# A change to a kernel

A Trainium2 kernel in Tile for eight cores. Each change is traced through the code before it is run; then its result is given, and at the end why.

## The inputs

From the reference program:

~~~python
kernel_name = 'mk_cond_resid_d1_seqx_r2_b8e4bc'
_drawn_inputs = setup_float32
def setup_float32(seed: int=0):
    np.random.seed(seed)
    _w = jnp.asarray
    def _rec_inputs():
        import jax
        import jax.numpy as jnp
        _rk = jax.random.key(0)
        x = 7.22e-05 + 1 * jax.random.normal(jax.random.fold_in(_rk, 1), (128, 128, 512), jnp.float32)
        _lenS = 128 - jax.random.randint(jax.random.fold_in(_rk, 7), (128,), 0, max(1, 128 // 4) + 1, jnp.int32)
        _lenS2 = 128 - jax.random.randint(jax.random.fold_in(_rk, 8), (128,), 0, max(1, 128 // 4) + 1, jnp.int32)
        cond_8 = jax.random.uniform(jax.random.fold_in(_rk, 11), (128, 8), jnp.float32, 0.0, 0.999837)
        return (x, cond_8)
    x, cond_8 = _rec_inputs()
    def _L0_cond_setup():
        import jax, jax.numpy as jnp
        import numpy as np
        key = jax.random.key(0)
        k1, k2, k3, k4, k5 = jax.random.split(key, 5)
        B, N, T, O, G = (32, 128, 512, 512, 8)
        x = jax.random.normal(k1, (B, N, T), dtype=jnp.float32)
        y = jax.random.uniform(k2, (B, G), dtype=jnp.float32)
        weight = jax.random.normal(k3, (G, O, T), dtype=jnp.float32) * (1.0 / np.sqrt(T))
        mask = jax.random.uniform(k4, (O, T), dtype=jnp.float32)
        bias = jax.random.normal(k5, (O,), dtype=jnp.float32)
        return {'x': x, 'y': y, 'weight': weight, 'mask': mask, 'bias': bias}
    _L0_cond_all = _L0_cond_setup()
    _L0_cond_in = {k: v for k, v in _L0_cond_all.items() if k in ('weight', 'mask', 'bias')}
    del _L0_cond_all
    return {'x': x, 'cond_8': cond_8, 'L0_cond_weight': _L0_cond_in['weight'], 'L0_cond_mask': _L0_cond_in['mask'], 'L0_cond_bias': _L0_cond_in['bias']}
def setup_float32(seed=0):
    import zlib
    import numpy as np
    out = dict(_drawn_inputs(seed))
    spreads = {}
    factors = {}
    for name, (base, spread) in spreads.items():
        noise = np.random.default_rng([zlib.crc32(name.encode()), seed]).standard_normal(out[name].shape)
        drawn = base * np.exp(spread * noise) if base else spread * noise
        out[name] = jnp.asarray(drawn.astype(out[name].dtype))
    for name, factor in factors.items():
        out[name] = (out[name] * factor).astype(out[name].dtype)
    return out
def setup_inputs():
    return {k: jnp.asarray(v).astype(jnp.bfloat16) for k, v in setup_float32(0).items()}
~~~

## The kernel

This version passes the check below.

~~~python
import numpy as np
import ml_dtypes
from concourse import mybir
from concourse.libnrt import get_dma_mask_from_physical
from concourse.replica_groups import CoreAddress, logical_to_physical_core_id
BF = mybir.dt.bfloat16
F32 = mybir.dt.float32
MULT = mybir.AluOpType.mult
ADD = mybir.AluOpType.add
PE, ACT, DVE, POOL, SP = (
    mybir.EngineType.PE,
    mybir.EngineType.Activation,
    mybir.EngineType.DVE,
    mybir.EngineType.Pool,
    mybir.EngineType.SP,
)
def input_shard_spec():
    return {
        "x": (("core_a", "core_b", "hbm"), None, None),
        "cond_8": (("core_a", "core_b", "hbm"), None),
    }
def _phys(arm, rank):
    return logical_to_physical_core_id(arm.logical - arm.logical % 8 + rank, arm.node_id_4)
def _consts():
    c = np.zeros((128, 144), np.float32)
    c[:, :128] = np.eye(128)
    for p in range(128):
        c[p, 128 + p // 8] = 1.0
    return c.astype(ml_dtypes.bfloat16)
def kernel(tc, ins, outs):
    nc = tc.nc
    x, y, w = ins["x"], ins["cond_8"], ins["L0_cond_weight"]
    mask, bias, out = ins["L0_cond_mask"], ins["L0_cond_bias"], outs[0]
    cdram = nc.inline_tensor(_consts(), name="consts")
    with (
        tc.sbuf_pool(name="keep", bufs=1) as keep,
        tc.sbuf_pool(name="wbp", bufs=5) as wbp,
        tc.psum_pool(name="pf", bufs=4) as pf,
        tc.psum_pool(name="po", bufs=3) as po,
        tc.psum_pool(name="pt", bufs=1) as pt,
    ):
        recv = keep.tile([128, 7, 8, 1024], BF, name="recv")
        cst = keep.tile([128, 144], BF, name="cst")
        ysb = keep.tile([16, 8], BF, name="ysb")
        brow = keep.tile([1, 512], BF, name="brow")
        ones = keep.tile([1, 128], BF, name="ones")
        yrep = keep.tile([16, 16, 8], BF, name="yrep")
        ybd = keep.tile([128, 16, 16], BF, name="ybd")
        bsb = keep.tile([128, 512], BF, name="bsb")
        xs = [[keep.tile([128, 4, 256], BF, name=f"x{u}{h}") for h in range(2)] for u in range(4)]
        xt = [keep.tile([128, 4, 4, 128], BF, name=f"xt{u}") for u in range(4)]
        wq = [keep.tile([128, 8, 512], BF, name=f"w{q}") for q in range(4)]
        mt = [keep.tile([128, 4, 128], BF, name=f"mt{q}") for q in range(4)]
        ident, delta = cst[:, :128], cst[:, 128:144]
        mraw = [keep.tile([128, 2, 512], BF, name=f"mr{h}") for h in range(2)]
        groups = [
            [[1], [2], [4], [5], [6], [3], [7]],
            [[1], [2, 4], [3, 5], [6, 7]],
            [[1], [4], [2], [5], [3], [6], [7]],
            [[1], [4], [2, 5], [3], [6, 7]],
            [[1], [4], [2, 5], [3], [6, 7]],
            [[1], [4, 2, 5], [3], [6, 7]],
            [[1], [4, 2, 5], [3], [6, 7]],
            [[1], [4, 2, 5], [3], [6, 7]],
            [[1], [4, 2, 5, 3], [6, 7]],
        ]
        shared = [recv[:], wq[2][:], wq[3][:], mraw[1][:]]
        with (
            tc.manual_schedule(engines={PE, ACT, DVE, POOL, SP}),
            tc.collective(replica_groups=[list(range(8))], shared_outs=shared, sems=3 + sum(len(g) for g in groups)) as cc,
        ):
            def load_x(u, b0=0, b1=4, queue=nc.sync, hs=(0, 1)):
                for h in hs:
                    queue.dma_start(
                        out=xs[u][h][:, b0:b1, :],
                        in_=x[4 * u + b0 : 4 * u + b1, :, 256 * h : 256 * h + 256].rearrange("b n o -> n b o"),
                    )
            def load_m(h, queue=nc.sync):
                queue.dma_start(
                    out=mraw[h][:], in_=mask[256 * h : 256 * h + 256, :].rearrange("(s p) t -> p s t", p=128)
                )
            def load_w(q, c0=0, c1=8, queue=nc.sync):
                queue.dma_start(
                    out=wq[q][:, c0:c1, :].rearrange("p c t -> p (c t)"),
                    in_=w[:, 128 * q : 128 * q + 128, :].rearrange("g (j c) t -> j g c t", c=8)[:, :, c0:c1, :]
                    .rearrange("j g c t -> j g (c t)"),
                )
            def push(arm, out_ap, in_ap, sem):
                root = _phys(arm, 0)
                cc.remote_dma(
                    out_ap,
                    in_ap,
                    remote_sem=sem,
                    pid=CoreAddress.from_physical(root).pnc,
                    routing_id=arm.pa.rid,
                    dma_engine_mask=get_dma_mask_from_physical(arm.pa.phys, root),
                )
            def engines(arm, rank):
                return bin(get_dma_mask_from_physical(_phys(arm, rank), _phys(arm, 0))).count("1")
            def weights():
                return wbp.tile([128, 4, 4, 128], BF, name="wb")
            def bank():
                return pf.tile([128, 512], F32, name="fp")
            nc.gpsimd.memset(ones[:], 1.0)
            load_w(0, 0, 4)
            nc.sync.dma_start(out=cst[:], in_=cdram[:])
            nc.sync.dma_start(out=ysb[:], in_=y[:])
            load_m(0)
            nc.sync.dma_start(out=brow[:], in_=bias[:].unsqueeze(0))
            load_x(0, 0, 2)
            load_w(0, 4, 8)
            load_w(1, 0, 6)
            load_w(1, 6, 8)
            load_x(0, 2, 4)
            load_x(1)
            load_x(2)
            load_x(3, 0, 2, hs=(0,))
            zero = weights()
            nc.vector.memset(zero[:, 0], 0.0)
            wp = bank()
            for _ in range(9):
                nc.tensor.matmul(
                    wp[:],
                    zero[:, 0, 0, :],
                    zero[:, 0].rearrange("p b o -> p (b o)"),
                    start=True,
                    stop=True,
                    skip_group_check=True,
                )
            yp = po.tile([128, 512], F32, name="op")
            nc.vector.tensor_copy(yrep[:], ysb[:].unsqueeze(1).to_broadcast([16, 16, 8]))
            nc.tensor.matmul(
                yp[:, :16], yrep[:].rearrange("b j g -> b (j g)"), ident[:16, :16], start=True, stop=True
            )
            nc.vector.tensor_tensor(
                out=ybd[:],
                in0=yp[:, :16].unsqueeze(2).to_broadcast([128, 16, 16]),
                in1=delta.unsqueeze(1).to_broadcast([128, 16, 16]),
                op=MULT,
            )
            def mask_t(h):
                p = pt.tile([128, 1024], BF, name="tp")
                for s in range(2):
                    for t in range(4):
                        nc.tensor.transpose(
                            p[:, (4 * s + t) * 128 : (4 * s + t) * 128 + 128],
                            mraw[h][:, s, 128 * t : 128 * t + 128],
                            ident,
                        )
                for s in range(2):
                    nc.scalar.copy(mt[2 * h + s][:].rearrange("p t o -> p (t o)"), p[:, 512 * s : 512 * s + 512])
            def mask_tail(s):
                p = po.tile([128, 512], F32, name="op")
                for t in range(4):
                    nc.tensor.matmul(
                        p[:, 128 * t : 128 * t + 128],
                        mraw[1][:, s, 128 * t : 128 * t + 128],
                        ident,
                        start=True,
                        stop=True,
                        skip_group_check=True,
                    )
                nc.scalar.copy(mt[2 + s][:].rearrange("p t o -> p (t o)"), p[:])
            def bias_rows():
                p = po.tile([128, 512], F32, name="op")
                nc.tensor.matmul(p[:], ones[:], brow[:], start=True, stop=True)
                nc.vector.tensor_copy(bsb[:], p[:])
            def x_t(u, pairs=(0, 1)):
                for pair in pairs:
                    p = pt.tile([128, 1024], BF, name="tp")
                    for t in range(4):
                        for bb in range(2):
                            nc.tensor.transpose(
                                p[:, (2 * t + bb) * 128 : (2 * t + bb) * 128 + 128],
                                xs[u][t // 2][:, 2 * pair + bb, 128 * (t % 2) : 128 * (t % 2) + 128],
                                ident,
                            )
                    nc.scalar.copy(
                        xt[u][:, :, 2 * pair : 2 * pair + 2, :],
                        p[:].rearrange("p (t b n) -> p t b n", t=4, b=2),
                    )
            def add_bias(u, h, b0=0, b1=4):
                nc.gpsimd.tensor_tensor(
                    out=xs[u][h][:, b0:b1, :],
                    in0=xs[u][h][:, b0:b1, :],
                    in1=bsb[:, 256 * h : 256 * h + 256].unsqueeze(1).to_broadcast([128, b1 - b0, 256]),
                    op=ADD,
                )
            def form_mm(p, u, q, t, c0=0, c1=8):
                pv = p[:].rearrange("p (b j c) -> p c b j", b=4, c=8)
                for c in range(c0, c1):
                    nc.tensor.matmul(
                        pv[:, c],
                        wq[q][:, c, 128 * t : 128 * t + 128],
                        ybd[:, 4 * u : 4 * u + 4, :],
                        start=True,
                        stop=True,
                        skip_group_check=True,
                    )
            def form_out(ps, wb, q, b0=0, b1=4, ts=(0, 1, 2, 3), copied=(1, 3)):
                def parts(t):
                    return (
                        wb[:, t, b0:b1, :],
                        ps[t][:].rearrange("p (b o) -> p b o", b=4)[:, b0:b1, :],
                        mt[q][:, t, :].unsqueeze(1).to_broadcast([128, b1 - b0, 128]),
                    )
                for t in [t for t in ts if t in copied]:
                    dst, src, _ = parts(t)
                    nc.scalar.copy(dst, src)
                for t in [t for t in ts if t not in copied]:
                    dst, src, msk = parts(t)
                    nc.vector.tensor_tensor(out=dst, in0=src, in1=msk, op=MULT)
            def form_end(wb, q, b0=0, b1=4, copied=(1, 3)):
                ts = slice(copied[0], copied[-1] + 1, 1 + (copied == (1, 3)))
                nc.vector.tensor_tensor(
                    out=wb[:, ts, b0:b1, :],
                    in0=wb[:, ts, b0:b1, :],
                    in1=mt[q][:, ts, :].unsqueeze(2).to_broadcast([128, len(copied), b1 - b0, 128]),
                    op=MULT,
                )
            def main_mm(u, q, wb, b0=0, b1=4):
                p = po.tile([128, 512], F32, name="op")
                for b in range(b0, b1):
                    for i, t in enumerate((0, 2, 1, 3)):
                        nc.tensor.matmul(
                            p[:, 128 * b : 128 * b + 128],
                            xt[u][:, t, b, :],
                            wb[:, t, b, :],
                            start=i == 0,
                            stop=i == 3,
                            skip_group_check=True,
                        )
                return p
            def main_out(p, u, q, b0=0, b1=4):
                h, s = q // 2, q % 2
                xv = xs[u][h][:, b0:b1, 128 * s : 128 * s + 128]
                pv = p[:].rearrange("p (b o) -> p b o", b=4)[:, b0:b1, :]
                nc.vector.tensor_tensor(out=xv, in0=pv, in1=xv, op=ADD)
            def main(u, q, wb, b0=0, b1=4):
                main_out(main_mm(u, q, wb, b0, b1), u, q, b0, b1)
            sems = iter(cc.sems)
            msem = next(sems)
            wsem = {3: next(sems), 4: next(sems)}
            gsem = [[next(sems) for _ in g] for g in groups]
            chunks = []
            def slot(rank, u, h, b0, b1):
                return recv[:, rank - 1, 4 * h + u, 256 * b0 : 256 * b1]
            def store(queue, rank, u, h, b0, b1):
                first = 16 * rank + 4 * u
                queue.dma_start(
                    out=out[first + b0 : first + b1, :, 256 * h : 256 * h + 256].rearrange("b n o -> n b o"),
                    in_=slot(rank, u, h, b0, b1).rearrange("n (b o) -> n b o", o=256)
                    if rank
                    else xs[u][h][:, b0:b1, :],
                )
            def ship(u, h, b0=0, b1=4):
                i = len(chunks)
                chunks.append((u, h, b0, b1))
                for arm in tc.SwitchCoreId([POOL], n=128):
                    rank = arm.logical % 8
                    if rank:
                        src = xs[u][h][:, b0:b1, :].rearrange("n b o -> n (b o)")
                        mine = [s for g, s in zip(groups[i], gsem[i]) if rank in g]
                        push(arm, slot(rank, u, h, b0, b1), src, mine[0])
                        flat = [wq[q][:].rearrange("p c t -> p (c t)") for q in range(4)]
                        if i == 2:
                            load_m(1, queue=nc.gpsimd)
                        if i in (1, 2):
                            load_w(2, 4 * i - 4, 4 * i, queue=nc.gpsimd)
                        if i in (2, 3):
                            load_w(3, 4 * i - 8, 4 * i - 4, queue=nc.gpsimd)
                        if i == 3 and rank == 1:
                            push(arm, mraw[1][:], mraw[1][:], msem)
                        if i in (3, 4) and rank == 1:
                            push(arm, flat[i - 1], flat[i - 1], wsem[i])
                    else:
                        if i == 0:
                            cc.wait_entry_barrier(synchronizes=shared)
                        if i < 2:
                            store(nc.gpsimd, 0, u, h, b0, b1)
                        if i == 3:
                            cc.wait_inc(msem, engines(arm, 1), acquire=[mraw[1][:]])
                        if i in (3, 4):
                            cc.wait_inc(wsem[i], engines(arm, 1), acquire=[wq[i - 1][:]])
            def store_all():
                for arm in tc.SwitchCoreId([POOL, SP], n=128):
                    if arm.logical % 8:
                        continue
                    for i, (u, h, b0, b1) in enumerate(chunks):
                        for g, s in zip(groups[i], gsem[i]):
                            cc.wait_inc(
                                s,
                                sum(engines(arm, r) for r in g),
                                acquire=[slot(r, u, h, b0, b1) for r in g],
                            )
                        own = [0] * (i > 1)
                        for r in own * (1 - h) + [r for g in groups[i] for r in g] + own * h:
                            store(nc.sync, r, u, h, b0, b1)
            def copied(u, h):
                return (1, 2, 3) if h else (1, 3)
            def form_start(u, q):
                wb = weights()
                ps = {t: bank() for t in (0, 1)}
                for t in (0, 1):
                    form_mm(ps[t], u, q, t)
                nc.scalar.copy(wb[:, 1].rearrange("p b o -> p (b o)"), ps[1][:])
                return wb, ps
            def form_finish(u, q, wb, ps, ts):
                ps.update({t: bank() for t in (2, 3)})
                for t in (2, 3):
                    form_mm(ps[t], u, q, t)
                form_out(ps, wb, q, ts=ts, copied=copied(u, q // 2))
                form_end(wb, q, copied=copied(u, q // 2))
            mask_t(0)
            wa, wc = weights(), weights()
            ps = [bank() for _ in range(4)]
            for t in range(4):
                form_mm(ps[t], 0, 0, t, 0, 4)
            bias_rows()
            x_t(0, (0,))
            add_bias(0, 0, 0, 2)
            for t in range(4):
                form_mm(ps[t], 0, 0, t, 4, 8)
            form_out(ps, wa, 0)
            wb = weights()
            ps1 = {t: po.tile([128, 512], F32, name="op") for t in (0, 1, 2)}
            ps1[3] = bank()
            for t in range(4):
                form_mm(ps1[t], 1, 0, t)
            form_out(ps1, wb, 0, ts=(0, 1))
            form_end(wa, 0)
            form_out(ps1, wb, 0, ts=(2, 3))
            ps = [bank() for _ in range(4)]
            for t in range(4):
                form_mm(ps[t], 0, 1, t, 0, 6)
            for t in range(4):
                form_mm(ps[t], 0, 1, t, 6, 8)
            form_out(ps, wc, 1, 0, 2)
            form_end(wc, 1, 0, 2)
            main(0, 0, wa, 0, 2)
            x_t(0, (1,))
            add_bias(0, 0, 2, 4)
            form_out(ps, wc, 1, 2, 4, ts=(0,))
            nc.vector.memset(xs[3][0][:, 2, 0:2], 0.0)
            nc.vector.memset(xs[3][1][:, 0, 0:2], 0.0)
            main(0, 1, wc, 0, 2)
            load_x(3, 2, 4, hs=(0,))
            load_x(3, hs=(1,))
            ship(0, 0, 0, 2)
            form_out(ps, wc, 1, 2, 4, ts=(1, 2, 3))
            form_end(wc, 1, 2, 4)
            wb1 = weights()
            ps = {0: bank()}
            form_mm(ps[0], 1, 1, 0)
            x_t(1, (0,))
            add_bias(1, 0, 0, 2)
            ps[1] = bank()
            form_mm(ps[1], 1, 1, 1)
            form_end(wb, 0)
            form_out(ps, wb1, 1, ts=(0, 1))
            main(0, 0, wa, 2, 4)
            main(0, 1, wc, 2, 4)
            ship(0, 0, 2, 4)
            x_t(1, (1,))
            add_bias(1, 0, 2, 4)
            ps.update({t: bank() for t in (2, 3)})
            for t in (2, 3):
                form_mm(ps[t], 1, 1, t)
            form_end(wb1, 1, copied=(1,))
            form_out(ps, wb1, 1, ts=(2, 3), copied=())
            steps = [(u, h) for h in range(2) for u in range(4)][1:]
            for k, (u, h) in enumerate(steps):
                if k:
                    form_finish(u, 2 * h, wb, ps1, (0, 2, 3))
                    if not h:
                        x_t(u, (1,))
                        add_bias(u, 0, 2, 4)
                    wb1 = weights()
                    ps = [bank() for _ in range(4)]
                    for t in range(4):
                        form_mm(ps[t], u, 2 * h + 1, t)
                    form_out(ps, wb1, 2 * h + 1, copied=copied(u, h))
                    form_end(wb1, 2 * h + 1, copied=copied(u, h))
                if (u, h) == (3, 0):
                    mask_tail(0)
                if k:
                    main(u, 2 * h, wb)
                else:
                    main(u, 2 * h, wb, 0, 2)
                    x_t(2, (0,))
                    add_bias(2, 0, 0, 2)
                    main(u, 2 * h, wb, 2, 4)
                nxt = steps[k + 1] if k + 1 < len(steps) else None
                if 1 <= k <= 4:
                    add_bias(k - 1, 1)
                def prepare():
                    x_t(nxt[0], (0,))
                    add_bias(nxt[0], 0, 0, 2)
                if nxt and k:
                    if not nxt[1]:
                        prepare()
                    if k > 1:
                        wb, ps1 = form_start(nxt[0], 2 * nxt[1])
                if (u, h) == (3, 0):
                    mask_tail(1)
                for b in (0, 2):
                    main(u, 2 * h + 1, wb1, b, b + 2)
                ship(u, h)
                if k < 2:
                    wb, ps1 = form_start(nxt[0], 2 * nxt[1])
            store_all()
~~~

## The check

Each version is built for the chip and then run in the instruction-level simulator with its race detector on. The run must end, and the outputs must be finite and agree with the reference within bounds. A version can fail by a data race, a semaphore race, a deadlock, NaN or inf, wrong values, a read of memory that it has not written, or a refusal by the build. The simulator fills memory that was never written with NaN and refuses most reads of bytes that still belong to an earlier tile. Tile gives a tile its slot at its first write; tiles of one tag take their slots in the order in which the code first writes them, while other ready work may be reordered; a deadlock over slots is found when the kernel is built.

## Change 1, to the kernel above

~~~diff
--- before.py
+++ after.py
@@ -55,19 +55,16 @@
         mraw = [keep.tile([128, 2, 512], BF, name=f"mr{h}") for h in range(2)]
         groups = [
             [[1], [2], [4], [5], [6], [3], [7]],
-            [[1], [2, 4], [3, 5], [6, 7]],
+            [[1], [4], [2, 5], [3, 6], [7]],
             [[1], [4], [2], [5], [3], [6], [7]],
             [[1], [4], [2, 5], [3], [6, 7]],
             [[1], [4], [2, 5], [3], [6, 7]],
-            [[1], [4, 2, 5], [3], [6, 7]],
-            [[1], [4, 2, 5], [3], [6, 7]],
-            [[1], [4, 2, 5], [3], [6, 7]],
-            [[1], [4, 2, 5, 3], [6, 7]],
         ]
+        groups += groups[1:]
         shared = [recv[:], wq[2][:], wq[3][:], mraw[1][:]]
         with (
             tc.manual_schedule(engines={PE, ACT, DVE, POOL, SP}),
-            tc.collective(replica_groups=[list(range(8))], shared_outs=shared, sems=3 + sum(len(g) for g in groups)) as cc,
+            tc.collective(replica_groups=[list(range(8))], shared_outs=shared, sems=3 + sum(len(g) for g in groups[:5])) as cc,
         ):
             def load_x(u, b0=0, b1=4, queue=nc.sync, hs=(0, 1)):
                 for h in hs:
@@ -241,7 +238,8 @@
             sems = iter(cc.sems)
             msem = next(sems)
             wsem = {3: next(sems), 4: next(sems)}
-            gsem = [[next(sems) for _ in g] for g in groups]
+            gsem = [[next(sems) for _ in g] for g in groups[:5]]
+            gsem += gsem[1:]
             chunks = []
             def slot(rank, u, h, b0, b1):
                 return recv[:, rank - 1, 4 * h + u, 256 * b0 : 256 * b1]
~~~

### Trace

1. The diff, in order.
- `groups[1]` goes from `[[1], [2, 4], [3, 5], [6, 7]]` to `[[1], [4], [2, 5], [3, 6], [7]]`.
- The four literal rows for chunks 5 to 8 go; `groups += groups[1:]` appends rows 1 to 4 again.
- `sems=` now counts only `groups[:5]`.
- `gsem` draws semaphores for five rows, then `gsem += gsem[1:]` puts the same semaphore objects in rows 5 to 8. No tile, pool tag, PSUM bank or shape changes.

2. Do the lists have the right length? `groups` is 5 long, and the right side is evaluated as 4 rows before extension, giving 9; `gsem` likewise gives 9. `ship` runs for (0,0,0,2), (0,0,2,4) and then once for each of the 7 `steps`: indices 0 to 8. Every index exists.

3. Does the semaphore count match the draws? Rows 0 to 4 hold 7, 5, 7, 5 and 5 groups, 29 in all; with `msem` and the two in `wsem` that is 32. `sems=3 + 29` is 32, so `next(sems)` never runs dry. The earlier total was 3 + 7+4+7+5+5+4+4+4+3 = 46.

4. Is each rank still in exactly one group of a row? Row 1: 1, 4, 2, 5, 3, 6, 7. Rows 2, 3 and 4 also cover 1 to 7. So `mine[0]` exists for each sender, and `store_all` stores each rank once per chunk. `own * (1 - h)` and `own * h` are unaffected.

5. Do the totals balance, or can a wait starve? For chunk 1, group [2, 5], the root waits `sum(engines(arm, r) for r in g)`, say E2+E5. Ranks 2 and 5 each push chunk 1 and chunk 5 on that semaphore, so 2(E2+E5) increments arrive for two waits of E2+E5. The counts balance and no hang follows from them.

6. Which increments can meet each wait? `push(arm, slot(rank, u, h, b0, b1), src, mine[0])` uses `gsem[1][2]` for chunk 1 and, through `gsem[5]`, the same object for chunk 5. The root's `cc.wait_inc` for chunk 1 can be met by any E2+E5 of them. The question is whether something orders rank 2's chunk 5 behind rank 5's chunk 1, or behind the root's wait.

7. Candidates for that order. The sender branch, `if rank:`, holds pushes and loads only; it contains no wait on the root's having consumed a chunk. The root's branch sends nothing back: `wait_entry_barrier` occurs once, at i == 0, before chunk 0. `msem` and `wsem` run from rank 1 to the root. So no line tells a sender that the root has consumed chunk 1. Rank 2's chunk 5 waits for rank 2's own compute, and rank 5's chunk 1 for rank 5's; neither waits for the other. The two are unordered; if rank 2 runs ahead, its chunk-5 increments can stand in for rank 5's missing chunk-1 ones.

8. Do single-rank groups escape, such as [1]? Chunks 1 and 5 from rank 1 use one semaphore over several engines. The Trainium skill on DMA says that two DMAs in flight on one semaphore let a wait pass early, because the later DMA's early engine completions fill the count, and asks for one semaphore per in-flight slot. Issue in order on POOL gives no completion order across engines. Distance in time between chunks 1 and 5 makes it unlikely, but nothing in the code forbids it.

9. The last and middle trips are the same: chunk 4 shares with chunk 8 the groups [[1], [4], [2, 5], [3], [6, 7]], and chunk 2 with chunk 6 has seven single groups. Chunk 0 alone keeps private semaphores. Where the root's wait falls is also no help: all pushes may already be outstanding when the root waits on chunk 1.

10. What about the bytes? `acquire=[slot(r, u, h, b0, b1) ...]` rests on that count; a wait passed early would let `store` read a `recv` slice that a remote write has not finished. Chunks 1 and 5 use distinct slices, so no write overwrites another. The data hazard follows from the semaphore ambiguity.

11. Weighing: capacity, indices and totals close. The remaining fault is that one wait can be met by increments of two chunks, with no message from root to senders between them. This is structural on every schedule, so a detector that follows ordering should meet it as a semaphore race, ahead of stale data, which needs unlucky timing.

Verdict before the run: it fails with a semaphore race (chance of passing: 12 in 100).

### Result

The version failed with a semaphore race.

~~~text
concourse.bass_interp.WorkerRaceCondition: Worker process crashed during simulation: 1 (exit code 1)
Worker 1 raised bass_rust.SemaphoreRace: SP (I-18732) waits for semaphore $115 collective_14_88 >= 8, which can be met by core 7 (I-569) (incremented it to 8) and also by core 7 (I-2209) (incremented it to 16): on hardware the wait may pass after either.
~~~

## Trying a fix

Step 8 found this, there for group [1]: `$115` with `>= 8` is a group [7] wait, chunk 1 or 2; core 7's I-569 and I-2209 are its pushes for that chunk and the chunk four later. One wait must count both, in every shared group.

~~~diff
--- before.py
+++ after.py
@@ -286,9 +286,10 @@
                         continue
                     for i, (u, h, b0, b1) in enumerate(chunks):
-                        for g, s in zip(groups[i], gsem[i]):
+                        both = chunks[i::4] if i else chunks[:1]
+                        for g, s in zip(groups[i] if i < 5 else [], gsem[i]):
                             cc.wait_inc(
                                 s,
-                                sum(engines(arm, r) for r in g),
-                                acquire=[slot(r, u, h, b0, b1) for r in g],
+                                len(both) * sum(engines(arm, r) for r in g),
+                                acquire=[slot(r, *c) for c in both for r in g],
                             )
                         own = [0] * (i > 1)
~~~

Chunks 1 to 4 each announce one doubled total, 16 for group [7], covering the slots of both chunks; chunks 5 to 8 announce nothing more, and chunk 0 stays single. No increment is left uncounted, and 32 semaphores remain. Stores of chunks 1 to 4 now wait for later pushes, but no sender waits on the root's having consumed a chunk, so no cycle arises. The remaining risk is in acquiring slots of two chunks through one wait. Chance of passing: 88 in 100.

The patched version passed the check.

The run confirms that doubled totals with both chunks' slots close the race; it was not run on a chip. The patch cures the fault, keeping 32 semaphores. It gives up an overlap: a remote store of chunk 1 must wait for chunk 5's push too, and later stores queue behind it on SP. The other place is `gsem`, one semaphore per chunk's group, at the cost of the sharing.

## Why change 1 failed

The deciding rule is the detector's: a remote increment that the wait did not count is reported when it is ordered neither after the wait nor after the increments that the wait counted. It comes from the tools' source.

Before the change each group of each chunk drew its own semaphore, awaited once for the full sum, so no increment was left uncounted.

On a chip no harm is shown by the runs, but the printed message says that on hardware the wait may pass after either.

The trace in hindsight. The verdict was right. Step 6 decided it, asking which increments can meet one wait, and step 7 closed it by finding no message from root to senders. Step 8 covers the single-rank case. The first run settles the doubt in step 11, whether the detector meets this as a semaphore race. The stale read of step 10 is not shown by the runs; it would need a wait passed early.

To carry over. When a change reuses a semaphore for a later remote push, look for something that orders the second push's increments behind the receiver's first wait or behind the increments which that wait counts, or for one wait that counts both; balanced totals over two waits do not supply it.
